# A change to a kernel

A Trainium2 kernel in raw Bass for eight cores. Each change is traced through the code before it is run; then its result is given, and at the end why.

## The inputs

The reference program's inputs, by name, type and shape, before any split over the cores:

~~~text
L0_attn_x: float32 [8, 1024, 256]
L0_attn_Wq_down: float32 [256, 1024]
L0_attn_Wk_down: float32 [256, 1024]
L0_attn_Wv_down: float32 [256, 1024]
L0_attn_Wq_up_c: float32 [64, 8]
L0_attn_Wq_up_e: float32 [64, 8]
L0_attn_Wk_up_c: float32 [64, 8]
L0_attn_Wk_up_e: float32 [64, 8]
L0_attn_Wv_up: float32 [64, 16]
L0_attn_Wc: float32 [256, 256]
L0_ffn_Win: float32 [256, 64]
L0_ffn_bin_: float32 [64]
L0_ffn_W1: float32 [64, 16]
L0_ffn_b1: float32 [64, 16]
L0_ffn_W2: float32 [64, 16]
L0_ffn_b2: float32 [64]
L0_ffn_Wout: float32 [64, 256]
L0_ffn_bout: float32 [256]
L0_c: float32 [8, 256]
L0_wmod: float32 [256, 1536]
L1_attn_W_in: float32 [1024, 256]
L1_attn_conv_w: float32 [512, 4]
L1_attn_conv_b: float32 [512]
L1_attn_A_log: float32 [16]
L1_attn_D: float32 [512]
L1_attn_W_x: float32 [96, 512]
L1_attn_W_dt: float32 [512, 64]
L1_attn_b_dt: float32 [512]
L1_attn_W_out: float32 [256, 512]
L1_ffn_W_exp: float32 [256, 1024]
L1_ffn_b_exp: float32 [1024]
L1_ffn_up_weights: float32 [10, 512, 2, 2]
L1_ffn_up_bias: float32 [1024]
L1_ffn_down_weights: float32 [10, 512, 2, 2]
L1_ffn_W_con: float32 [1024, 256]
L1_ffn_b_con: float32 [256]
L1_ffn_down_bias: float32 [256]
L1_c: float32 [8, 256]
L1_wmod: float32 [256, 1536]
~~~

## The kernel

This version passes the check below. Parts that the changes do not touch are left out, as marked.

~~~python
from contextlib import ExitStack
import concourse.bass as bass
from concourse import mybir
P = 128
ALU = mybir.AluOpType
ACT = mybir.ActivationFunctionType
F32 = mybir.dt.float32
BF16 = mybir.dt.bfloat16
I32 = mybir.dt.int32
AX_X = mybir.AxisListType.X
MASKED = -1e30
LN_EPS = 1e-5
HALF = 512
DONE = 10 ** 6
class Count:
    def __init__(self, sem, per, unit=1):
        self.sem, self.per, self.unit, self.made = sem, per, unit, 0
    def step(self, ins):
        self.made += 1
        ins.then_inc(self.sem, self.unit)
    def at(self, n):
        return n * self.unit
class After:
    def __init__(self, count, before):
        self.sem, self.step, self.count, self.before = count.sem, count.step, count, before
    def at(self, n):
        return self.count.at(self.before + n)
def adaln_kernel(nc, t):
    T, C = t["out"].shape
    H, L, DH, DE = 16, 64, 16, 8
    NT, CT, NH = T // P, C // P, T // HALF
    SCALE = float(DH) ** -0.5
    M, J = 64, 16
    DI, TAPS = t["L1_attn_conv_w"].shape
    R = t["L1_attn_W_dtT"].shape[0]
    S = t["L1_attn_A_log"].shape[0]
    DTL = DI // P
    F = t["L1_ffn_W_expT"].shape[0]
    FT = F // P
    LOW, HIGH = P.bit_length() - 1, FT.bit_length() - 1
    LOW_W = sum(FT * 2 ** (lv + 1) for lv in range(LOW))
    PIECES = 3
    PIECE_OF = ((0, 0, 0, 1, 1, 2), (0, 1, 2, 0, 1, 0))
    KROWS = len(PIECE_OF[0]) * DH
    NEAR = KROWS + PIECES
    HG = 4
    UNITS = [(g, half) for g in range(H // HG - 2) for half in range(NH)]
    UNITS += [(g, half) for half in range(NH) for g in range(H // HG - 2, H // HG)]
    BLOCKS = [(g * HG + h, q, k) for g, half in UNITS for q in range(half * NT // NH, (half + 1) * NT // NH)
              for k in range(q + 1) for h in range(HG)]
    PER_CHUNK = 8
    CHUNKS = len(BLOCKS) // PER_CHUNK
    SPARTS = [(h, q, a, min(a + HALF, (q + 1) * P)) for h in range(H) for q in range(NT)
# ... lines 54 to 56 left out
    MAXES, LAG = len(SPARTS) * HG // H, 2
    MAX_PER_STEP, LEAD = 4, 15
    MAX_STEPS = MAXES // MAX_PER_STEP
    STEPS = LEAD + CHUNKS + LAG + 1
    UP_TURNS = H // HG * (MAX_STEPS + 2)
    V_STEP, V_BANKS, UP_STEPS = 0, (4, 5), (10, 12, 14, 16)
    MADE, SSM_LOADS = 8, 9
    J_PE = J - 6
    HRING, URING, ABANKS, OUT_BANKS = 7, 4, (4, 6), (4, 5)
    SCALED, TURN_BANKS, SUM_BANKS = (4,), (0, 1, 2), (3,)
    Z_BANKS, Z_PLACE, Z_STEP = ((2, 3), (0, 1)), 90, 4
    XR = R + 2 * S
    TH, QU = NT // NH, HALF // 2
    FRONT, DBANKS, DOWN_BANKS = ((6, 7), (0, 1)), (4, 5), (2, 3)
    LN_BANKS = {1: FRONT, 2: FRONT, 3: ((0, 1), (6, 7))}
    X_BANK, XD_AT = 5, 58
    XR_BANKS = (FRONT[0], (1, 3))
    FRONT_STEP, RATE, LATE = LEAD + half_ends[-3] + LAG + 3, 2.20, 55
    GIVES_WAY = ((0, 0, 1), (51, 53, 2.0), (64, 86, 2.0), (70, 96, 1.5), (84, 117, 2.5))
    DOWN_PLACE = LATE + 1
    MAX_BANKS = (6, 7, 0, 1, 2, 3)
    def max_bank(n):
        return MAX_BANKS[n % len(MAX_BANKS)] if n < MAXES else MAX_BANKS[n % 2]
    with ExitStack() as ctx:
        def sb(name, shape, dt=F32):
            return ctx.enter_context(nc.sbuf_tensor(name, shape, dt))
        sems = {}
        def ev(name):
            if name not in sems:
                sems[name] = ctx.enter_context(nc.semaphore(name))
            return sems[name]
        counts = []
        def count(name, per, unit=1):
            counts.append((name, Count(ev(name), per, unit)))
            return counts[-1][1]
        PS = ctx.enter_context(nc.psum_tensor("PS", [P, 8, 512], F32))
# ... lines 93 to 128 left out
        X = sb("X", [P, NT, C])
# ... lines 130 to 136 left out
        n_rest = sb("n_rest", [HG * NT, P])
        n_pieces = sb("n_pieces", [HG * NT, PIECES, P], BF16)
        recip = sb("recip", [P, 2, NT])
        c_t = sb("c_t", [P, NT, S])
# ... lines 141 to 152 left out
        ARENA = 25856
        arena = sb("arena", [P, ARENA])
        def part(at, cols, dt=F32, rows=P):
            words = cols if dt == F32 else cols // 2
            assert at + words <= ARENA, (at, words)
            v = arena[0:rows, at:at + words]
            return v if dt == F32 else v.bitcast(dt)
        at = 0
# ... lines 161 to 165 left out
        def flat(tile):
            return tile[:, :, :].rearrange("p a n -> p (a n)")
# ... lines 168 to 170 left out
        MOD_ROWS = ((0, 3), (1, 0), (1, 3))
# ... lines 172 to 179 left out
        V_COLS = NT * H * (DH + 1)
        v_flat = part(16384, V_COLS + 16)
        v_aug = v_flat[:, 0:V_COLS].rearrange("p (i h d) -> p i h d", i=NT, h=H)
        P_AT, P_RING = 16384 + V_COLS + 16, 4
        rope_e, rope_r, qk_rest, pieces = [], [], [], []
        for at in (8192, P_AT):
            rope_e.append(part(at, T))
            rope_r.append(part(at + T, T))
            qk_rest.append(part(at + 2 * T, 2 * T).rearrange("p (e t) -> p e t", e=2))
            pieces.append(part(at + 4 * T, PIECES * 2 * T, BF16).rearrange("p (n e t) -> p n e t", n=PIECES, e=2))
        pT = [part(P_AT + i * PER_CHUNK * P, PER_CHUNK * P) for i in range(P_RING)]
        y_at = part(P_AT + P_RING * PER_CHUNK * P, NT * C).rearrange("p (i c) -> p i c", i=NT)
# ... lines 192 to 197 left out
        at = T * (HRING + 2)
# ... lines 199 to 214 left out
        def qk_psum_c(m):
            return PS[:, (0, 6)[m]:(0, 6)[m] + 2, :].rearrange("p a n -> p (a n)")
        def half_tiles(h):
            return slice(h * NT // NH, (h + 1) * NT // NH)
        def tokens(x, h):
            return x.rearrange("(i p) c -> p i c", p=P)[:, half_tiles(h), :]
        def dram(name, shape, dt=F32):
            return nc.dram_tensor(name, shape, dt, kind="Internal").ap()
        b_d = dram("b_d", (S, T))
        ones_d = dram("ones_d", (P, 384), BF16)
        x_loaded = [count(f"x_loaded_{h}", 1, 16) for h in range(NH)]
        x_stored = [count(f"x_stored_{n}", 1, 16) for n in range(NT // 2)]
        own = {"dve": count("dve_own", None), "pool": count("pool_own", None)}
        norm_ready = count("norm_ready", 1)
        xn_even = count("xn_even", NT // 2)
        xn_odd = count("xn_odd", NT // 2)
        hT_psum = count("hT_psum", NT)
        hT_ready = count("hT_ready", CT * NH)
        qk_psum = count("qk_psum", 6)
        qk_e_read = count("qk_e_read", 2)
        qk_r_read = count("qk_r_read", 2)
        v_psum = count("v_psum", NT)
        v_ready = count("v_ready", NT)
        roped = count("roped", 2)
        piece1 = count("piece1", 4)
        rest1 = count("rest1", 4)
        piece2 = count("piece2", 4)
        piece3 = count("piece3", 4)
        stacks_in = count("stacks_in", 4 * len(PIECE_OF[0]) + 1, 16)
        smax_psum = count("smax_psum", len(SPARTS))
        smax_read = count("smax_read", len(SPARTS))
        negm_ready = count("negm_ready", H // HG)
        negm_T = count("negm_T", H // HG)
        negm_split = count("negm_split", H // HG)
        negm_in = count("negm_in", PIECES * H // HG, 16)
        s_psum = count("s_psum", CHUNKS)
        p_ready = count("p_ready", CHUNKS)
        pv_done = count("pv_done", CHUNKS)
        oT_ready = count("oT_ready", NH * H // HG)
        o_psum = count("o_psum", NH * H // HG)
        o_read = count("o_read", NH * H // HG)
        gated = count("gated", 3)
        w_con_ready = count("w_con_ready", FT // 2)
        x_biased1 = count("x_biased1", NH)
        res_psum = count("res_psum", 2 * NT)
        x_added = count("x_added", 2 * NT)
        def halves(name, per):
            return [count(f"{name}_{h}", per) for h in range(NH)]
        def in_a_row(name, per):
            c = count(name, NH * per)
            return [After(c, h * per) for h in range(NH)]
        yT_psum, yT_ready = in_a_row("yT_psum", CT), in_a_row("yT_ready", CT)
        proj_psum, proj_added = in_a_row("proj_psum", 2), in_a_row("proj_added", 2)
        s0_psum, s0_ready = in_a_row("s0_psum", 1), in_a_row("s0_ready", 1)
# ... lines 269 to 278 left out
        NORMS = ((1, 0), (2, 0), (1, 1), (2, 1), (3, 0), (3, 1))
        def by_norm(name, per):
            c = count(name, len(NORMS) * per)
            return {n: [After(c, NORMS.index((n, h)) * per) for h in range(NH)] for n in (1, 2, 3)}
# ... lines 283 to 301 left out
        last_of = {
            "ln_a0": [(hT_ready, CT * NH)],
            "qkv": [(piece3, 4)],
            "attend": [],
        }
        def begins(eng, name):
            names = list(last_of)
            for c, n in last_of[names[names.index(name) - 1]]:
                eng.wait_ge(c.sem, c.at(n))
        def whole(bank):
            return PS[:, bank, :]
        def pair(bank):
            return PS[:, bank, :].rearrange("p (i c) -> p i c", i=2)
        def half_cols(h):
            return slice(h * HALF, (h + 1) * HALF)
        def due(parts):
            return [[next(steps), steps] for steps in parts]
        def advance(parts, until):
            while True:
                first = min(parts, key=lambda part: part[0])
                if first[0] > until:
                    return
                first[0] = next(first[1], DONE)
        def place(h, p):
            if h:
                return LATE + p
            first, at, rate = [way for way in GIVES_WAY if p >= way[0]][-1]
            return at + rate * (p - first)
        def at_step(st):
            return RATE * (st - FRONT_STEP)
        def own_step(engine, eng, ins):
            o = own[engine]
            o.step(ins)
            eng.wait_ge(o.sem, o.at(o.made))
        ROWS = len(PIECE_OF[0])
        def stack_piece(queue, m, n, e):
            stack = (q_st, k_st)[m]
            for i in range(ROWS):
                if PIECE_OF[m][i] == n:
                    rows = slice(ROWS * e + i, KROWS, 2 * ROWS)
                    stacks_in.step(queue.dma_start(stack[rows], pieces[m][:, n, e, :]))
        block = ctx.enter_context(nc.Block())
        @block.sync
        def _(sp):
            sp.dma_start(cT[:, :, :].rearrange("p l k -> p (l k)"), t["cT"]).then_inc(ev("c_loaded"), 16)
            for k in range(CT):
                sp.dma_start(wmod[0][k][:, 0:2 * C], t["L0_wmod"][k * P:(k + 1) * P, 0:2 * C]).then_inc(
                    ev("mod_a_loads"), 16)
            for h in range(NH):
                x_loaded[h].step(sp.dma_start(x_in[:, half_tiles(h), :], tokens(t["x"], h)))
            for m, n in enumerate("qkv"):
                sp.dma_start(wT[m], t[f"W{n}T"].rearrange("(k p) c -> p k c", p=P)).then_inc(
                    ev(f"{n}_loads"), 16)
            sp.dma_start(cos[:, :], t["cos"]).then_inc(ev("rope_loads"), 16)
            sp.dma_start(sin[:, :], t["sin"]).then_inc(ev("rope_loads"), 16)
            for k in range(CT):
                sp.dma_start(wmod[0][k][:, 2 * C:], t["L0_wmod"][k * P:(k + 1) * P, 2 * C:]).then_inc(ev("mod_loads"), 16)
                sp.dma_start(wmod[1][k], t["L1_wmod"][k * P:(k + 1) * P, :]).then_inc(ev("mod_loads"), 16)
            sp.wait_ge(ev("ones_row_set"), 1)
            sp.dma_start(ones_d, ones_row).then_inc(ev("ones_out"), 16)
            def load(name, dst, src):
                sp.dma_start(dst, src).then_inc(ev(name), 16)
            def by_rows(name):
                return t[name].rearrange("(k p) n -> p k n", p=P)
            load("attn_loads", w_c[:, :, :], by_rows("L0_attn_Wc"))
            load("ffn0_loads", w_in0[:, :, :], by_rows("L0_ffn_Win"))
            load("ffn0_loads", ffn0_rows[:, :], t["ffn0_rows"])
            load("ffn0_loads", bias_out0[:, :], t["L0_ffn_bout"].partition_broadcast(P))
            sp.wait_ge(ev("ones_out"), 16)
            def wait(c, n):
                sp.wait_ge(c.sem, c.at(n))
            wait(piece3, 1)
            for n in range(PIECES):
                stack_piece(sp, 0, n, 0)
            wait(stacks_in, 2 * ROWS)
            stacks_in.step(sp.dma_start(k_st[KROWS:NEAR].rearrange("n h t -> n (h t)"),
                                        ones_d.rearrange("a c -> (a c)").rearrange("(n x) -> n x", n=PIECES)))
            wait(piece3, 3)
            for n in range(PIECES):
                stack_piece(sp, 1, n, 0)
            sp.wait_ge(ev("mod_b_ready"), 2)
            sp.wait_ge(ev("mod_done"), 1)
            load("up_loads", X[:, :, :], by_rows("L1_ffn_W_expT"))
            load("up_loads", low_w[:, :], t["up_low"])
            load("high_loads", high_w[:, 0].rearrange("p l i j a -> p (l i j a)"), t["up_high"])
            load("high_loads", high_w[:, 1].rearrange("p l i j a -> p (l i j a)"), t["down_high"])
            load("high_loads", bexp[:, :], t["b_exp"])
            load("high_loads", up_bias[:, :], t["up_bias"])
            sp.wait_ge(ev("gates_ready"), 1)
            load("down_loads", w_con[:, :, :], by_rows("L1_ffn_W_con"))
            load("down_loads", bias_out1[:, :], t["L1_ffn_b_con"].partition_broadcast(P))
            load("down_loads", dn_bias, t["L1_ffn_down_bias"].partition_broadcast(P))
            load("ssm_loads", a_neg[:, :], t["L1_attn_A_log"].partition_broadcast(P))
            load("ssm_loads", w_in1[:, :, :], by_rows("L1_attn_W_inT"))
            load("ssm_loads", conv_w[:, :, :], by_rows("L1_attn_conv_w"))
            load("ssm_loads", conv_b[:, :], t["conv_b"])
            load("ssm_loads", b_dt[:, :], t["b_dt"])
            load("ssm_loads", d_all[:, :], t["L1_attn_D"].partition_broadcast(P))
            load("ssm_loads", w_x[:, :, 0:R + 2 * S], by_rows("L1_attn_W_xT"))
            load("ssm_loads", w_dt[:, :], t["L1_attn_W_dtT"])
            load("ssm_loads", w_out1[:, :, :], by_rows("L1_attn_W_outT"))
            sp.wait_ge(ev("up_paths"), 1)
            load("down_loads", low_w[:, :], t["down_low"])
            for hg in range(H // HG):
                wait(negm_split, hg + 1)
                for n in range(PIECES):
                    row = KROWS + n
                    negm_in.step(sp.dma_start(
                        q_st[row:row + 1, hg * HG:(hg + 1) * HG].rearrange("n h t -> n (h t)"),
                        n_pieces[:, n, :]))
            for h in range(NH):
                wait(x_rows_ready[h], 1)
                b_out[h].step(sp.dma_start(b_d[:, half_cols(h)], x_rows[R:R + S, half_cols(h)]))
            for h in range(NH):
                wait(b_out[h], 1)
            for s in range(S):
# ... lines 418 to 420 left out
                if s >= 2:
                    wait(u_ready, (s - 1) * DTL)
                bb_in[s % 2].step(sp.dma_start(bb[(s + 1) % 2], b_d[s].partition_broadcast(P)))
        @block.gpsimd
        def _(pool):
# ... lines 426 to 461 left out
            def high_level(x, side, m, scratch, done):
# ... lines 463 to 465 left out
                A, Bh = v[:, :, 0], v[:, :, 1]
                pieces = [(a, slice(a * step, (a + 1) * step)) for a in range(FT // 2 // step)]
                if step == 1:
                    pieces = [(None, slice(0, FT // 2))]
                def tile(half, a):
                    return half[:, :, 0] if a is None else half[:, a]
                def weight(i, j, pairs):
                    i, j = (j, i) if side else (i, j)
                    w = high_w[:, side, m, i, j, pairs]
                    return w.unsqueeze(2).broadcast_to([P, pairs.stop - pairs.start, n])
                t0, t1, t2 = (z[:, 0:FT // 2 * n].rearrange("p (a c) -> p a c", a=FT // 2) for z in scratch)
                def times(to, half, i, j):
                    for a, pairs in pieces:
                        ins = pool.tensor_tensor(to[:, pairs], tile(half, a), weight(i, j, pairs), ALU.mult)
                    return ins
                times(t0, A, 0, 0)
                times(t1, Bh, 0, 1)
                own_step("pool", pool, times(t2, A, 1, 0))
                for a, pairs in pieces:
                    ins = pool.tensor_tensor(tile(A, a), t0[:, pairs], t1[:, pairs], ALU.add)
                own_step("pool", pool, ins)
                own_step("pool", pool, times(t0, Bh, 1, 1))
                for a, pairs in pieces:
                    ins = pool.tensor_tensor(tile(Bh, a), t2[:, pairs], t0[:, pairs], ALU.add)
                ins.then_inc(ev(done), 1)
                steps_done[done] = steps_done.get(done, 0) + 1
                pool.wait_ge(ev(done), steps_done[done])
            steps_done = {}
            pool.wait_ge(ev("gates_ready"), 1)
            pool.wait_ge(ev("attn_loads"), 16)
            gated.step(pool.tensor_tensor(w_c[:, :, :], w_c[:, :, :],
                                          gates[:, 0:1, :].broadcast_to([P, CT, C]), ALU.mult))
            pool.wait_ge(ev("up_loads"), 32)
            paths("up_paths", True)
            pool.wait_ge(ev("ffn0_loads"), 16 * 3)
            own_step("pool", pool, pool.tensor_tensor(bias_out0[:, :], bias_out0[:, :], gates[:, 1, :], ALU.mult))
            gated.step(pool.tensor_tensor(w_out0[:, :], w_out0[:, :], gates[:, 1, :], ALU.mult))
            pool.wait_ge(ev("high_loads"), 64)
            pool.wait_ge(ev("down_loads"), 64)
            pool.wait_ge(ev("up_copied"), FT // 2 + 1)
            paths("down_paths", False)
            pool.wait_ge(ev("down_paths"), 1)
            for m in range(HIGH):
                high_level(X[:, :, :], 0, m, high_t, "up_levels")
            for m in range(HIGH):
                high_level(bexp[:, :].unsqueeze(2), 0, m, [bexp_t[:, i] for i in range(3)], "bias_levels")
            own_step("pool", pool, pool.tensor_tensor(gelu_b[:, :], bexp[:, :], up_bias[:, :], ALU.add))
            own_step("pool", pool, pool.tensor_tensor(bias_out1[:, :], bias_out1[:, :], dn_bias, ALU.add))
            own_step("pool", pool, pool.tensor_tensor(bias_out1[:, :], bias_out1[:, :], gates[:, 3, :], ALU.mult))
            pool.wait_ge(ev("ssm_loads"), 16 * SSM_LOADS)
            gated.step(pool.tensor_tensor(w_out1[:, :, :], w_out1[:, :, :],
                                          gates[:, 2:3, :].broadcast_to([P, DTL, C]), ALU.mult))
            for m in reversed(range(HIGH)):
                high_level(w_con[:, :, :], 1, m, high_t, "down_levels")
            def steps(h):
                yield place(h, 20)
                pool.wait_ge(ln_hT[1][h].sem, ln_hT[1][h].at(CT))
                rows = X[:, half_tiles(h), :]
                x_biased[h].step(pool.tensor_tensor(rows, rows, bias_out0[:, :].unsqueeze(1).broadcast_to([P, TH, C]),
                                                    ALU.add))
                for d in range(DTL):
                    yield place(h, 74 + 3 * d)
                    pool.wait_ge(dt_corr[h].sem, dt_corr[h].at(d + 1))
                    pool.wait_ge(dt_max[h].sem, dt_max[h].at(d + 1))
                    dt = dt_t[:, d, half_cols(h)]
                    dt_sum[h].step(pool.tensor_tensor(dt, dt, sp_c[h][d % 2], ALU.add))
# ... lines 532 to 545 left out
            for h in range(NH):
                pool.wait_ge(ln_hT[3][h].sem, ln_hT[3][h].at(CT))
                rows = X[:, half_tiles(h), :]
                x_biased1.step(pool.tensor_tensor(rows, rows, bias_out1[:, :].unsqueeze(1).broadcast_to([P, TH, C]),
                                                  ALU.add))
        @block.scalar
        def _(act):
            A = nc.scalar.activation
# ... lines 554 to 561 left out
                act.wait_ge(hT_psum.sem, hT_psum.at((g + 1) * NT // NH))
                for k in range(CT):
                    hT_ready.step(A(hT[:, k, g * HALF:(g + 1) * HALF], PS[:, 2 * k + g, :], ACT.Identity,
                                    bias=mod_b[:, 0, 1, k:k + 1], scale=mod_b[:, 0, 0, k:k + 1]))
            act.wait_ge(hT_ready.sem, hT_ready.at(CT * NH))
            begins(act, "qkv")
            def first_piece(u):
                m, e = divmod(u, 2)
                if e:
                    act.wait_ge(roped.sem, roped.at(m + 1))
                    src = rope_e[m]
                else:
                    act.wait_ge(qk_psum.sem, qk_psum.at(3 * m + 1))
                    src = qk_psum_c(m)
                piece1.step(A(pieces[m][:, 0, e], src, ACT.Copy))
            def second_piece(u):
                m, e = divmod(u, 2)
                act.wait_ge(rest1.sem, rest1.at(u + 1))
                piece2.step(A(pieces[m][:, 1, e], qk_rest[m][:, e], ACT.Copy))
            first_piece(0)
            second_piece(0)
            first_piece(1)
            first_piece(2)
            second_piece(1)
            second_piece(2)
            act.wait_ge(ev("ones_out"), 16)
            act.wait_ge(piece3.sem, piece3.at(2))
            for n in range(PIECES):
                stack_piece(act, 0, n, 1)
            first_piece(3)
            second_piece(3)
            act.wait_ge(stacks_in.sem, stacks_in.at(2 * ROWS))
            act.wait_ge(piece3.sem, piece3.at(4))
            for n in range(PIECES):
                stack_piece(act, 1, n, 1)
            act.wait_ge(ev("mod_done"), 1)
            A(gates[:, :, :].rearrange("p g c -> p (g c)"), PS[:, 0:2, :].rearrange("p a n -> p (a n)"),
              ACT.Copy).then_inc(ev("gates_copied"), 1)
            for i in range(NT):
                act.wait_ge(v_psum.sem, v_psum.at(i + 1))
                ins = A(v_aug[:, i, :, 0:DH], PS[:, V_BANKS[i % 2], 0:C].rearrange("p (h d) -> p h d", h=H), ACT.Copy)
                v_ready.step(ins)
            def up_product(r):
                act.wait_ge(ev("up_psum"), r + 1)
                A(X[:, 2 * r:2 * r + 2, :].rearrange("p f c -> p (f c)"), PS[:, 5, :], ACT.Copy).then_inc(
                    ev("up_copied"), 1)
                if r == FT // 2 - 1:
                    A(bexp[:, :], PS[:, 4, 0:FT], ACT.Copy).then_inc(ev("up_copied"), 1)
            def up_turned(r):
                act.wait_ge(ev("up_T"), r + 1)
                A(w_exp[:, r // 2, (r % 2) * HALF:(r % 2 + 1) * HALF], PS[:, 6 + r % 2, :], ACT.Copy).then_inc(
                    ev("w_exp_ready"), 1)
            def wait(c, n):
                act.wait_ge(c.sem, c.at(n))
            def norm_odd(n, h):
                act.wait_ge(ev("mod_b_ready"), 2)
                wait(ln_ready[n][h], 1)
                for i in range(h * TH + 1, (h + 1) * TH, 2):
                    ln_odd[n][h].step(A(normal[n][:, i], X[:, i], ACT.Identity, bias=norm[:, 5, i:i + 1],
                                        scale=norm[:, 4, i:i + 1]))
            def norm_turned(n, h):
                l, kind = n // 2, (n % 2) * 2
                wait(ln_xT[n][h], 1)
                for k in range(CT):
                    ln_hT[n][h].step(A(hT[:, k, half_cols(h)], whole(LN_BANKS[n][h][k]), ACT.Identity,
                                       bias=mod_b[:, l, kind + 1, k:k + 1], scale=mod_b[:, l, kind, k:k + 1]))
# ... lines 628 to 681 left out
            def keep_z(i):
                wait(z_psum, i + 1)
                z_kept.step(A(z_tiles[i], whole(Z_BANKS[i // TH][i % 2]), ACT.Copy))
            def gates_of_x():
                for i in range(TH):
                    yield Z_PLACE + Z_STEP * i + 2
                    keep_z(i)
# ... lines 689 to 701 left out
            def scale_states(s, i):
                n = s * len(SCALED) + SCALED.index(i)
                wait(h_T, s * NT + i + 1)
                if s:
                    wait(y_summed, n - len(SCALED) + 1)
                y_scaled.step(A(scaled_t[SCALED.index(i)], whole(TURN_BANKS[(s * NT + i) % len(TURN_BANKS)]), ACT.Copy,
                                scale=c_t[:, i, s:s + 1]))
# ... lines 709 to 758 left out
        def _(dve):
            V = nc.vector
            def own_(ins):
                own_step("dve", dve, ins)
            def rotated_columns():
                dve.wait_ge(ev("bd_loads"), 16)
                for m in range(2):
                    e = bd[:, m, 16:32].rearrange("p (n two) -> p n two", two=2)
                    r = bd[:, m, 32:48].rearrange("p (n two) -> p n two", two=2)
                    V.tensor_scalar(r[:, :, 0], e[:, :, 1], -1.0, None, ALU.mult).then_inc(ev("bd_ready"), 1)
                    V.tensor_copy(r[:, :, 1], e[:, :, 0]).then_inc(ev("bd_ready"), 1)
            def folded(m):
                dve.wait_ge(ev("fold_psum"), m + 1)
                for k in range(CT):
                    src = PS[:, 4 + 2 * m + k, 0:384].rearrange("p (a n j) -> p a n j", a=8, n=3)
                    for n in range(3):
                        dst = w_qk[:, k, m, n, :].rearrange("p (r a h) -> p h a r", a=8, h=2)
                        for h in range(2):
                            last = V.tensor_copy(dst[:, h], src[:, :, n, DE * h:DE * h + DE])
                last.then_inc(ev("folded"), 1)
            def folded_v():
                dve.wait_ge(ev("fold_psum"), 3)
                V.tensor_copy(w_v[:, :, :].rearrange("p k c -> p (k c)"), PS[:, 5, :]).then_inc(ev("folded"), 1)
            def modulation(first, scales, shifts):
                dst = mod_b[:, :, :, :].rearrange("p l n k -> p (l n) k")[:, first:first + 2 * scales.shape[1], :]
                V.tensor_scalar(dst[:, 0::2], scales, 1.0, None, ALU.add)
                V.tensor_copy(dst[:, 1::2], shifts).then_inc(ev("mod_b_ready"), 1)
            def later_modulations():
                dve.wait_ge(ev("made"), MADE)
                dve.wait_ge(ev("mod_psum"), 2)
                diagonal = ident[:, :].unsqueeze(1).broadcast_to([P, 2 * CT, P])
                for b in range(len(MOD_ROWS)):
                    last = V.tensor_tensor(mod_diag[:, b], mod_rows[:, b], diagonal, ALU.mult)
                own_(last)
                own_(V.tensor_reduce(mod_cols.rearrange("p b n k -> p (b n k)"), mod_diag, AX_X, ALU.add))
                modulation(2, mod_cols[:, :, 1], mod_cols[:, :, 0])
            def clamp_gates():
                dve.wait_ge(ev("gates_copied"), 1)
                own_(V.tensor_scalar(gate_sign, gates[:, :, :], 0.0, 2.0, ALU.is_ge, ALU.mult))
                own_(V.scalar_tensor_tensor(out=gates[:, :, :], in0=gates[:, :, :], scalar=-1.0, in1=gates[:, :, :],
                                            op0=ALU.mult, op1=ALU.max))
                own_(V.tensor_scalar(gates[:, :, :], gates[:, :, :], 0.25, None, ALU.max))
                V.scalar_tensor_tensor(out=gates[:, :, :], in0=gate_sign, scalar=1.0, in1=gates[:, :, :],
                                       op0=ALU.subtract, op1=ALU.mult).then_inc(ev("gates_ready"), 1)
            def inverse_root(ready, rows, chain):
                var, less_half, bits, y, r, less_mean = (norm[:, i, rows] for i in range(6))
                chain(V.tensor_scalar(var, mv[:, rows, 1], LN_EPS, None, ALU.add))
                V.tensor_scalar(less_half, var, -0.5, None, ALU.mult)
                chain(V.tensor_scalar(bits.bitcast(I32), var.bitcast(I32), 1, None, ALU.logical_shift_right))
                chain(V.tensor_scalar(r.bitcast(I32), bits.bitcast(I32), -1.0, float(0x5f3759df),
                                      ALU.mult, ALU.add))
                for _ in range(3):
                    chain(V.tensor_tensor(y, r, r, ALU.mult))
                    chain(V.tensor_tensor(y, y, less_half, ALU.mult))
                    chain(V.scalar_tensor_tensor(out=r, in0=y, scalar=1.5, in1=r, op0=ALU.add, op1=ALU.mult))
                ready.step(V.scalar_tensor_tensor(out=less_mean, in0=mv[:, rows, 0], scalar=-1.0, in1=r,
                                                  op0=ALU.mult, op1=ALU.mult))
            def normalize(x, chain):
                for i in range(NT):
                    last = V.bn_aggr(mv[:, i], bn[:, i])
                chain(last)
                inverse_root(norm_ready, slice(0, NT), chain)
                r = norm[:, 4]
                for i in range(0, NT, 2):
                    xn_even.step(V.tensor_scalar(xn[:, i], x[:, i], mv[:, i, 0:1], r[:, i:i + 1],
                                                 ALU.subtract, ALU.mult))
                dve.wait_ge(xn_even.sem, xn_even.at(NT // 2))
            def normalize_input(chain):
                for h in range(NH):
                    dve.wait_ge(x_loaded[h].sem, x_loaded[h].at(1))
                    for i in range(h * NT // NH, (h + 1) * NT // NH):
                        last = V.bn_stats(bn[:, i], x_in[:, i])
                chain(last)
                dve.wait_ge(ev("mod_psum"), 1)
                columns = PS[:, 3, 0:2 * CT].rearrange("p (n k) -> p n k", k=CT)
                modulation(0, columns[:, 0:1], columns[:, 1:2])
                normalize(x_in, chain)
# ... lines 836 to 843 left out
            def wait(c, n):
                dve.wait_ge(c.sem, c.at(n))
            def add_residuals(n, i, bank):
                wait(res_psum, n * NT + i + 1)
                x_added.step(V.tensor_tensor(X[:, i], X[:, i], PS[:, bank, 0:C], ALU.add))
                if n == 0 and i % TH:
                    wait(x_added, i)
                    V.bn_stats(bn[:, i - 1], X[:, i - 1])
                if n == 0 and i % TH == TH - 1:
                    wait(x_added, i + 1)
                    own_(V.bn_stats(bn[:, i], X[:, i]))
# ... lines 855 to 858 left out
            def times_cos(m):
                wait(qk_psum, 3 * m + 2)
                e = PS[:, (2, 0)[m]:(2, 0)[m] + 2, :].rearrange("p a n -> p (a n)")
                qk_e_read.step(V.tensor_tensor(rope_e[m], e, cos[:, :], ALU.mult))
            def turned(m):
                wait(qk_psum, 3 * m + 3)
                r = PS[:, (4, 2)[m]:(4, 2)[m] + 2, :].rearrange("p a n -> p (a n)")
                qk_r_read.step(V.tensor_tensor(rope_r[m], r, sin[:, :], ALU.mult))
                wait(qk_e_read, m + 1)
                wait(qk_r_read, m + 1)
                roped.step(V.tensor_tensor(rope_e[m], rope_e[m], rope_r[m], ALU.add))
            def rest(u):
                m, e = divmod(u, 2)
                if e:
                    wait(roped, m + 1)
                wait(piece1, u + 1)
                src = rope_e[m] if e else qk_psum_c(m)
                rest1.step(V.tensor_tensor(qk_rest[m][:, e], src, pieces[m][:, 0, e], ALU.subtract))
            def third_piece(u):
                m, e = divmod(u, 2)
                wait(piece2, u + 1)
                wait(rest1, u + 1)
                piece3.step(V.tensor_tensor(pieces[m][:, 2, e], qk_rest[m][:, e], pieces[m][:, 1, e],
                                            ALU.subtract))
            rest(0)
# ... lines 884 to 897 left out
            clamp_gates()
            wait(piece3, 4)
            def spread_w2():
                dve.wait_ge(ev("made"), MADE)
                dve.wait_ge(ev("ffn0_loads"), 16 * 3)
                for j in range(J_PE):
                    last = V.tensor_scalar(diag_w2[:, j], ident[:, :], w2[:, j:j + 1], None, ALU.mult)
                last.then_inc(ev("diag_ready"), 1)
            begins(dve, "attend")
            def row_maxima(n):
                h, q, a, z = SPARTS[n]
                wait(smax_psum, n + 1)
                smax_read.step(V.tensor_reduce(slots[:, h * NT + q, a // HALF:a // HALF + 1],
                                               PS[:, max_bank(n), 0:z - a], AX_X, ALU.max))
            def split_maxima(hg):
                wait(smax_read, (hg + 1) * MAXES)
                negm_ready.step(V.tensor_reduce(negm[:, :], slots[:, hg * HG * NT:(hg + 1) * HG * NT, :],
                                                AX_X, ALU.max, negate=True))
                wait(negm_T, hg + 1)
                if hg:
                    wait(negm_in, PIECES * hg)
                rows = PS[0:HG * NT, 6, 0:P]
                own_(V.tensor_copy(n_pieces[:, 0], rows))
                own_(V.tensor_tensor(n_rest[:, :], rows, n_pieces[:, 0], ALU.subtract))
                own_(V.tensor_copy(n_pieces[:, 1], n_rest[:, :]))
                negm_split.step(V.tensor_tensor(n_pieces[:, 2], n_rest[:, :], n_pieces[:, 1], ALU.subtract))
            def outputs_to_sbuf(n):
                wait(pv_done, half_ends[n] + 1)
                if n:
                    wait(o_psum, n)
                oT_ready.step(V.tensor_copy(oT[0], PS[:, 4, :]))
            def divide(n):
                hg, half = UNITS[n]
                wait(o_psum, n + 1)
                o = PS[:, 5, :].rearrange("p (i h d) -> p i h d", i=4, h=HG)
                own_(V.reciprocal(o_rec, o[:, :, :, DH]))
                for i in range(4):
                    ins = V.tensor_tensor(
                        y_at[:, 4 * half + i, hg * HG * DH:(hg + 1) * HG * DH].rearrange("p (h d) -> p h d", h=HG),
                        o[:, i, :, 0:DH], o_rec[:, i, :].unsqueeze(2).broadcast_to([P, HG, DH]), ALU.mult)
                o_read.step(ins)
            def residuals(h, psum, added, source):
                for p in range(2):
                    rows = slice(h * TH + 2 * p, h * TH + 2 * p + 2)
                    wait(psum, p + 1)
                    added.step(V.tensor_tensor(X[:, rows, :], source[:, rows, :], pair(FRONT[h][p]), ALU.add))
                wait(added, 2)
                for i in range(h * TH, (h + 1) * TH):
                    last = V.bn_stats(bn[:, i], X[:, i])
                own_(last)
            def norm_half(n, h):
                for i in range(h * TH, (h + 1) * TH):
                    last = V.bn_aggr(mv[:, i], bn[:, i])
                own_(last)
                inverse_root(ln_ready[n][h], half_tiles(h), own_)
                for i in range(h * TH, (h + 1) * TH, 2):
                    ln_even[n][h].step(V.tensor_scalar(normal[n][:, i], X[:, i], mv[:, i, 0:1], norm[:, 4, i:i + 1],
                                                       ALU.subtract, ALU.mult))
            def times_d(h, i):
                wait(d_psum[h], i + 1)
                d_read[h].step(V.tensor_tensor(y_s[:, h * TH + i], whole(DBANKS[i % 2]), d_all[:, :], ALU.mult))
# ... lines 959 to 1021 left out
            def down_weights():
                for r in range(FT // 2):
                    yield DOWN_PLACE + 5 * r + 2
                    dve.wait_ge(ev("down_psum"), r + 1)
                    w_con_ready.step(V.tensor_tensor(w_con[:, 2 * r:2 * r + 2, :], pair(DOWN_BANKS[r % 2]),
                                                     gates[:, 3:4, :].broadcast_to([P, 2, C]), ALU.mult))
# ... lines 1028 to 1044 left out
            ADDED = [i for i in range(NT) if i not in SCALED]
            def add_y(s, i):
                n = s * len(ADDED) + ADDED.index(i)
                wait(h_T, s * NT + i + 1)
                if s:
                    wait(y_added, n - len(ADDED) + 1)
                y_added.step(V.scalar_tensor_tensor(out=y_s[:, i], in0=whole(TURN_BANKS[(s * NT + i) % len(TURN_BANKS)]),
                                                    scalar=c_t[:, i, s:s + 1], in1=y_s[:, i],
                                                    op0=ALU.mult, op1=ALU.add))
# ... lines 1054 to 1066 left out
            AHEAD = len(ADDED) - 1
# ... lines 1068 to 1092 left out
        def _(pe):
            mm, tr = nc.tensor.matmul, nc.tensor.transpose
            def modulation(out, l, kind, k):
                for kk in range(CT):
                    c = kind * C + k * P
                    last = mm(out, wmod[l][kk][:, c:c + P], cT[:, l, kk:kk + 1], start=(kk == 0), stop=(kk == CT - 1))
                return last
            KINDS = (1, 0, 4, 3)
# ... lines 1101 to 1107 left out
            def fold(m, out):
                w = 32 if m == 2 else 48
                for k in range(CT):
                    for a in range(8):
                        last = mm(out(k)[:, a * w:(a + 1) * w], wT[m][:, a, k * P:(k + 1) * P], bd[:, m, 0:w],
                                  start=True, stop=True)
                return last
            def turn_xn(g):
                for i in range(g * NT // NH, (g + 1) * NT // NH):
                    c = (xn_even, xn_odd)[i % 2]
                    pe.wait_ge(c.sem, c.at(i // 2 + 1))
                    for k in range(CT):
                        last = tr(PS[:, 2 * k + g, (i % 4) * P:(i % 4 + 1) * P],
                                  xn[:, i, k * P:(k + 1) * P], ident[:, :])
                    hT_psum.step(last)
# ... lines 1123 to 1132 left out
            def wait(c, n):
                pe.wait_ge(c.sem, c.at(n))
# ... lines 1135 to 1166 left out
            def values(i):
                if i == 0:
                    pe.wait_ge(ev("folded"), 3)
                if i >= 2:
                    wait(v_ready, i - 1)
                for k in range(CT):
                    last = mm(PS[:, V_BANKS[i % 2], 0:C], hT[:, k, i * P:(i + 1) * P], w_v[:, k, :],
                              start=(k == 0), stop=(k == CT - 1))
                v_psum.step(last)
            def up_product(r):
                if r == 0:
                    wait(v_ready, NT)
                    pe.wait_ge(ev("up_paths"), 1)
                    pe.wait_ge(ev("gates_copied"), 1)
                    pe.wait_ge(ev("high_loads"), 64)
                else:
                    pe.wait_ge(ev("up_copied"), r)
                for f in (2 * r, 2 * r + 1):
                    mm(PS[:, 4, f:f + 1], path[:, f, :], bexp[:, f:f + 1], start=True, stop=True)
                    last = mm(PS[:, 5, (f % 2) * C:(f % 2 + 1) * C], path[:, f, :], X[:, f, :], start=True, stop=True)
                last.then_inc(ev("up_psum"), 1)
            def turn_up(r):
                if r == 0:
                    pe.wait_ge(ev("up_levels"), HIGH)
                    pe.wait_ge(ev("down_levels"), HIGH)
                    wait(negm_split, H // HG)
                if r >= 2:
                    pe.wait_ge(ev("w_exp_ready"), r - 1)
                k, f0 = r // 2, (r % 2) * 4
                for f in range(4):
                    last = tr(PS[:, 6 + r % 2, f * P:(f + 1) * P], X[:, f0 + f, k * P:(k + 1) * P], ident[:, :])
                last.then_inc(ev("up_T"), 1)
            def down_product(r):
                if r == 0:
                    pe.wait_ge(ev("down_paths"), 1)
                if r >= 2:
                    wait(w_con_ready, r - 1)
                for f in (2 * r, 2 * r + 1):
                    last = mm(PS[:, DOWN_BANKS[r % 2], (f % 2) * C:(f % 2 + 1) * C], path[:, f, :], w_con[:, f, :],
                              start=True, stop=True)
                last.then_inc(ev("down_psum"), 1)
            begins(pe, "attend")
            wait(rest1, 4)
            wait(stacks_in, 4 * len(PIECE_OF[0]) + 1)
            pe.wait_ge(ev("gates_copied"), 1)
            pe.wait_ge(ev("mod_b_ready"), 2)
            def scores_for_max(n):
                h, q, a, z = SPARTS[n]
                if n % MAXES == 0 and n:
                    wait(negm_split, n // MAXES)
                ring = len(MAX_BANKS) if n < MAXES else 2
                if n >= ring:
                    wait(smax_read, n - ring + 1)
                bank = max_bank(n)
                diag = z == (q + 1) * P
                last = mm(PS[:, bank, 0:z - a], q_st[0:KROWS, h, q * P:(q + 1) * P], k_st[0:KROWS, h, a:z],
                          start=True, stop=not diag)
                if diag:
                    last = mm(PS[:, bank, z - a - P:z - a], identb[:, :], mask_qk[:, :], start=False, stop=True)
                smax_psum.step(last)
            def scores(g, part_of):
                if g >= 2 and part_of == 0:
                    wait(p_ready, g - 1)
                for n in range(part_of * PER_CHUNK // 2, (part_of + 1) * PER_CHUNK // 2):
                    h, q, k = BLOCKS[PER_CHUNK * g + n]
                    o = PS[:, 2 * (g % 2) + n // 4, (n % 4) * P:(n % 4 + 1) * P]
                    last = mm(o, k_st[0:NEAR, h, k * P:(k + 1) * P], q_st[0:NEAR, h, q * P:(q + 1) * P],
                              start=True, stop=k < q)
                    if k == q:
                        last = mm(o, identb[:, :], mask_kq[:, :], start=False, stop=True)
                if part_of:
                    s_psum.step(last)
            def turn(n):
                wait(oT_ready, n + 1)
                if n:
                    wait(o_read, n)
                for i in range(4):
                    last = tr(PS[:, 5, i * P:(i + 1) * P], oT[0][:, i * P:(i + 1) * P], ident[:, :])
                o_psum.step(last)
# ... lines 1246 to 1262 left out
            def norm_half(n, h):
                for i in range(h * TH, (h + 1) * TH):
                    wait((ln_even, ln_odd)[i % 2][n][h], (i - h * TH) // 2 + 1)
                    for k in range(CT):
                        last = tr(PS[:, LN_BANKS[n][h][k], (i - h * TH) * P:(i - h * TH + 1) * P],
                                  normal[n][:, i, k * P:(k + 1) * P], ident[:, :])
                ln_xT[n][h].step(last)
            def turn_x(h, i):
                if i >= 2:
                    wait(d_read[h], i - 1)
                at = (h * TH + i) * P
                for d in range(DTL):
                    last = tr(PS[:, DBANKS[i % 2], d * P:(d + 1) * P], xs[:, d, at:at + P], ident[:, :])
                d_psum[h].step(last)
            def steps(h):
# ... lines 1278 to 1317 left out
                for i in range(TH):
                    rows = slice(M * (i // 2), M * (i // 2) + M)
                    last = mm(PS[:, FRONT[h][i // 2], (i % 2) * C:(i % 2 + 1) * C], g0[h][rows, (i % 2) * P:(i % 2 + 1) * P],
                              w_out0[rows, :], start=True, stop=True)
                    if i % 2:
                        ffn0_psum[h].step(last)
# ... lines 1324 to 1365 left out
            def gate_of_x(i):
                if i % TH >= 2:
                    wait(z_kept, i - 1)
                elif i < TH:
                    wait(w_con_ready, FT // 2)
                else:
                    wait(dt_max[1], DTL)
                for k in range(CT):
                    last = mm(whole(Z_BANKS[i // TH][i % 2]), hT[:, k, i * P:(i + 1) * P], w_in1[:, k, DI:2 * DI],
                              start=(k == 0), stop=(k == CT - 1))
                z_psum.step(last)
            def gates_of_x():
                for i in range(TH):
                    yield Z_PLACE + Z_STEP * i
                    gate_of_x(i)
            def down_weights():
                for r in range(FT // 2):
                    yield DOWN_PLACE + 5 * r
                    down_product(r)
            parts = due([steps(h) for h in range(NH)] + [down_weights(), gates_of_x()])
            for st in range(STEPS):
# ... lines 1387 to 1396 left out
                if g in unit_starts:
                    wait(negm_in, PIECES * (UNITS[unit_starts.index(g)][0] + 1))
                for part_of in range(2):
                    if 0 <= g < CHUNKS:
# ... lines 1401 to 1418 left out
            def sum_states(s, i):
                n, bank = s * len(SCALED) + SCALED.index(i), SUM_BANKS[SCALED.index(i)]
                if s == 0:
                    mm(whole(bank), ident[:, :], y_s[:, i], start=True, stop=False)
                wait(y_scaled, n + 1)
                y_summed.step(mm(whole(bank), ident[:, :], scaled_t[SCALED.index(i)], start=False, stop=(s == S - 1)))
            def turned_used(n):
                s, i = divmod(n, NT)
                before = len([x for x in SCALED if x < i])
                if i in SCALED:
                    wait(y_scaled, s * len(SCALED) + before + 1)
                else:
                    wait(y_added, s * (NT - len(SCALED)) + i - before + 1)
# ... lines 1432 to 1493 left out
CORES = 8
_TRANSPOSED = {
# ... lines 1496 to 1499 left out
_COLUMNS = {"conv_b": "L1_attn_conv_b", "b_dt": "L1_attn_b_dt", "up_bias": "L1_ffn_up_bias", "b_exp": "L1_ffn_b_exp"}
_AS_THEY_COME = [
# ... lines 1502 to 1505 left out
def low_levels(weights, low, down):
# ... lines 1507 to 1511 left out
    for lv in (reversed(range(low)) if down else range(low)):
        s = 2 ** lv
        bit = (p >> lv) & 1
        if down:
            a = np.arange(size // (2 * s))[None, None, :]
            pair = (f * (size // (2 * s)) + a) * s + p % s
            both = [weights[lv][pair, bit, h] for h in range(2)]
            levels.append(np.stack(both, axis=3).reshape(size, -1))
        else:
            r = np.arange(s)[None, None, :]
            pair = ((f * size + p) >> (lv + 1)) * s + r
            both = [weights[lv][pair, h, bit] for h in range(2)]
            levels.append(np.stack(both, axis=2).reshape(size, -1))
    return np.concatenate(levels, axis=1)
def high_levels(weights, low):
    size = 2 ** low
    w = weights[low:].reshape(weights.shape[0] - low, -1, size, 2, 2)
    return w.transpose(2, 0, 3, 4, 1).reshape(size, -1)
def kernel(**inputs):
# ... lines 1531 to 1536 left out
    def give(name, a):
        a = np.ascontiguousarray(a)
        arrays[f"in_{name}"] = a
        t[name] = nc.dram_tensor(f"in_{name}", a.shape, _mybir.dt.from_np(a.dtype), kind="ExternalInput").ap()
# ... lines 1541 to 1543 left out
    for core in range(CORES):
# ... lines 1545 to 1554 left out
    for name, source in _COLUMNS.items():
        give(name, np.asarray(inputs[source]).reshape(-1, P).T)
    rows = [np.asarray(inputs[f"L0_ffn_{n}"]) for n in ("bin_", "b2", "W1", "b1", "W2", "Wout")]
    rows = np.concatenate([r.reshape(r.shape[0], -1) for r in rows], axis=1)
    give("ffn0_rows", np.concatenate([rows, rows], axis=0))
    up = [[np.asarray(inputs[f"L0_attn_{n}"]) for n in names] for names in
          (("Wq_up_c", "Wq_up_e"), ("Wk_up_c", "Wk_up_e"), ("Wv_up",))]
    L, DE = up[0][0].shape
# ... lines 1563 to 1574 left out
    T, DE = x.shape[1], 8
    inv = (1.0 / np.float32(10000.0) ** (np.arange(0, DE, 2, dtype=np.float32) / np.float32(DE))).astype(np.float32)
    angle = (np.arange(T, dtype=np.float32)[:, None] * inv[None, :]).astype(np.float32)
    rows = np.repeat(np.concatenate([angle, angle], axis=1).T, 16, axis=0)
    give("cos", np.cos(rows).astype(np.float32))
    give("sin", np.sin(rows).astype(np.float32))
    t["out"] = nc.dram_tensor("out_0", x.shape[1:], _mybir.dt.float32, kind="ExternalOutput").ap()
    adaln_kernel(nc, t)
    r = _run(nc, [{**arrays, **o} for o in own], core_ids=list(range(CORES)))
    return np.stack([r.results[core]["out_0"] for core in range(CORES)])
~~~

## The check

Each version is built for the chip and then run in the instruction-level simulator with its race detector on. The run must end, and the outputs must be finite and agree with the reference within bounds. A version can fail by a data race, a semaphore race, a deadlock, NaN or inf, wrong values, a read of memory that it has not written, or a refusal by the build. The simulator fills memory that was never written with NaN and refuses most reads of bytes that still belong to an earlier tile.

## Change 1, to the kernel above

~~~diff
--- before.py
+++ after.py
@@ -491,6 +491,13 @@
                 steps_done[done] = steps_done.get(done, 0) + 1
                 pool.wait_ge(ev(done), steps_done[done])
             steps_done = {}
+            pool.wait_ge(piece3.sem, piece3.at(2))
+            for n in range(PIECES):
+                stack_piece(pool, 0, n, 1)
+            pool.wait_ge(stacks_in.sem, stacks_in.at(2 * ROWS))
+            pool.wait_ge(piece3.sem, piece3.at(4))
+            for n in range(PIECES):
+                stack_piece(pool, 1, n, 1)
             pool.wait_ge(ev("gates_ready"), 1)
             pool.wait_ge(ev("attn_loads"), 16)
             gated.step(pool.tensor_tensor(w_c[:, :, :], w_c[:, :, :],
@@ -584,16 +591,8 @@
             first_piece(2)
             second_piece(1)
             second_piece(2)
-            act.wait_ge(ev("ones_out"), 16)
-            act.wait_ge(piece3.sem, piece3.at(2))
-            for n in range(PIECES):
-                stack_piece(act, 0, n, 1)
             first_piece(3)
             second_piece(3)
-            act.wait_ge(stacks_in.sem, stacks_in.at(2 * ROWS))
-            act.wait_ge(piece3.sem, piece3.at(4))
-            for n in range(PIECES):
-                stack_piece(act, 1, n, 1)
             act.wait_ge(ev("mod_done"), 1)
             A(gates[:, :, :].rearrange("p g c -> p (g c)"), PS[:, 0:2, :].rearrange("p a n -> p (a n)"),
               ACT.Copy).then_inc(ev("gates_copied"), 1)
~~~

### Trace

1. Hunk 1 (gpsimd, after `steps_done = {}`): adds waits on `piece3` at 2, `stacks_in` at `2 * ROWS` and `piece3` at 4, with six `stack_piece(pool, 0, n, 1)` DMAs into `q_st` and six `stack_piece(pool, 1, n, 1)` into `k_st`. Hunk 2 (scalar): removes the same twelve DMAs and their waits, plus `act.wait_ge(ev("ones_out"), 16)`.

2. Rows. `ROWS` is 6, `KROWS` 96. `slice(ROWS * e + i, KROWS, 12)` gives for e=1, i=0 rows 6, 18, ..., 90; for i=5 rows 11, ..., 95. SP's e=0 starts at rows 0 to 5. The two queues' rows are disjoint, eight rows per DMA, as before the change.

3. `stacks_in` counts. Its steps are 6 from SP (q), 6 from pool (q), 1 for the ones rows, 6 from SP (k) and 6 from pool (k): 25, equal to `4 * len(PIECE_OF[0]) + 1`. Can another increment meet the wait at 12, value 192? SP issues its 13th kind of step only after `wait(stacks_in, 2 * ROWS)`, and pool issues k pieces only after its own wait at 12. Only the twelve q DMAs can form 192. PE's wait at 25 needs all 400. Each DMA adds 16, as the Trainium skill's DMA page requires, and only full sums are waited for.

4. Sources. Who writes `pieces[0][:, 0..2, 1]` before the pool DMA? ScalarE writes n=0 and n=1, VectorE writes n=2. `third_piece(u)` has `wait(piece2, u + 1)` and `wait(rest1, u + 1)`; `rest(u)` has `wait(piece1, u + 1)`. So `piece3` at 2 carries both ScalarE writes of u=1, and `piece3` at 4 carries those of u=3. Moving the issuer off ScalarE loses no source ordering.

5. Deadlock? Pool now stops for `piece3` at 4 before `gates_ready`. In the printed VectorE tail `clamp_gates()` is followed by `wait(piece3, 4)`. The old ScalarE stream waited for `piece3` at 4 before signalling `gates_copied`, and `clamp_gates` waits for that. The passing run thus needed all third pieces before the gates, so pool waits for nothing that depends on its later `gated` or `up_paths`. SP's wait at 12 is met by pool after `piece3` at 2. No cycle shows.

6. ScalarE now reaches the gate copy earlier. Does it read banks 0 and 1 too soon? `act.wait_ge(ev("mod_done"), 1)` remains. PE's lines that fill the banks are left out, but that event remains the producer's signal. Its next write is `v_aug` at arena words 16384 to 18575. `pieces[0]` ends at 8192 + 4096 + 3072 = 15360, and `rope_e[1]` starts at 18576, so outstanding stack DMAs read neither. `second_piece(3)` waits for `rest1` at 4, which follows `roped` at 2, so the rotary work is complete too.

7. Later overwrites of `pieces[1]` (words 22672 to 25743): `y_at` starts at 18576 + 4096 = 22672, the same place. VectorE writes it after `o_psum`, which follows PE's attention, which waits for `stacks_in` at 25. `pT` at 18576 to 22671 is overwritten only after scores, behind the same wait. Closed by `wait(stacks_in, 4 * len(PIECE_OF[0]) + 1)`.

8. The dropped `ones_out` wait. It covered the DMA from `ones_row` to `ones_d`. The reader of `ones_d` is the `k_st[KROWS:NEAR]` DMA on SP, behind `sp.wait_ge(ev("ones_out"), 16)`; that use stays ordered. Could `ones_row` share bytes with `q_st`? If so, pool's q DMAs could write while SP's DMA still reads, a data race, since neither printed pool wait carries `ones_out`. The placement of both tiles and the early pool lines are left out, so this stays an open risk and not a shown fault.

9. Legality. A DMA from the gpsimd queue is software-generated. Source and destination are both SBUF, with no transpose; the skill's DMA page ties only transpose to the hardware queues. Each source spans 128 partitions with 2048-byte rows, few descriptors. Contention with VectorE's shared port could delay the descriptors but changes no order. Neighbouring pool instructions `gated` touch `w_c`, not the stacks.

10. Weighing. Counts, source ordering, overwrites and progress all close on printed lines. The riskiest new access is the pool read of ScalarE's pieces, closed by `wait(piece2, u + 1)` ahead of `piece3`. The residual doubt is the removed `ones_out` wait: a data race if `ones_row` aliases `q_st`. The forecast is a pass, with that reservation.

Verdict before the run: it passes the check (chance of passing: 57 in 100).

### Result

The version failed with a data race.

~~~text
RaceCondition: Single-core race (core 0)
WRITE(arena) without proper synchronization with prior op READ(arena) that updates ones_out to 16, but this WRITE only waited on ones_out >= 0. Both are SDMA packets (numbered per (queue, engine) ring, over the whole run, in the order their producers registered them): prior is packets on HWDGE queue of SP (qSPDynamicHW) engines 0,1,2,3,4,5,6,7,8,9,10,11,12,13,14,15 (#14 on engine 0); current is packets on SWDGE queue 0 (qPoolDynamic) engines 0,1,2,3,4,5,6,7 (#0 on engine 0): different DMA queues, and nothing but a waited semaphore orders packets across queues. Remedy: wait the earlier DMA's se [cut]
Prior Instruction I-67 :  SP DMACopy wait:S[ones_row_set]>=1 out=[dt.bfloat16@ones_d_set:[[384, 128], [1, 384]]] in=[dt.bfloat16@arena_set+8192:[[51712, 128], [1, 384]]] queue=qSPDynamicHW mode=Copy oob_is_err=True cce_op=AluOpType.bypass single_packet=False ant_dge_precooked=True  update:S[ones_out]+=16
Current Instruction I-186 :  PL DMACopy wait:S[piece3]>=2 out=[dt.bfloat16@arena_set+310272:[[620544, 8], [1024, 16], [1, 1024]]] in=[dt.bfloat16@arena_set+25600:[[51712, 128], [1, 1], [1, 1024]]] queue=qPoolDynamic mode=Copy oob_is_err=True cce_op=AluOpType.bypass single_packet=False ant_dge_precooked=False  update:S[stacks_in]+=16
~~~

## Trying a fix

Step 8 left this open. The message settles it: I-67 is SP's `ones_d` copy reading `ones_row` in the arena, and I-186 is pool's first `stack_piece(pool, 0, n, 1)`, whose only wait is `piece3` at 2. The removed `ones_out` wait at 16 has to stand before the pool's DMAs.

~~~diff
--- before.py
+++ after.py
@@ -492,4 +492,5 @@
                 pool.wait_ge(ev(done), steps_done[done])
             steps_done = {}
+            pool.wait_ge(ev("ones_out"), 16)
             pool.wait_ge(piece3.sem, piece3.at(2))
             for n in range(PIECES):
~~~

With `ones_out` at 16 waited for on the pool queue, the read by I-67 has ended before any of the pool's twelve stack writes. SP issues that copy before its own first `piece3` wait, so no cycle arises, and no count changes. The second pool batch follows in the same stream. The remaining risk is another ordering the ScalarE queue used to carry, in left-out pool or ScalarE lines, such as arena reuse before `stacks_in` is complete. Chance of passing: 77 in 100.

The patched version stopped with an error in the simulator.

~~~text
RuntimeError: Attempt to update semaphore #123 stacks_in in software dma but it must start at 0 and instead its value is 96
~~~

### A second try, on top of the first

The data race is gone; a second fault that it hid now shows. The message says that a software DMA updates `stacks_in`, which must start at 0 but holds 96. SP's six `stack_piece(sp, 0, n, 0)` copies add 6 * 16 = 96 to it before pool's first `stack_piece(pool, 0, n, 1)`. The Trainium skill's DMA page asks for a dedicated semaphore that is 0 at its first DMA use. The change put a software queue on a semaphore that hardware queues share. Pool's copies, all with e = 1, need their own count of 12; `stacks_in` keeps SP's 6 + 1 + 6 = 13. SP and pool must then wait for 6 on each in place of 12, and PE for 13 and 12 in place of 25.

~~~diff
--- before.py
+++ after.py
@@ -241,5 +241,6 @@
         piece2 = count("piece2", 4)
         piece3 = count("piece3", 4)
-        stacks_in = count("stacks_in", 4 * len(PIECE_OF[0]) + 1, 16)
+        stacks_in = count("stacks_in", 2 * len(PIECE_OF[0]) + 1, 16)
+        stacks_in_pool = count("stacks_in_pool", 2 * len(PIECE_OF[0]), 16)
         smax_psum = count("smax_psum", len(SPARTS))
         smax_read = count("smax_read", len(SPARTS))
@@ -340,5 +341,5 @@
                 if PIECE_OF[m][i] == n:
                     rows = slice(ROWS * e + i, KROWS, 2 * ROWS)
-                    stacks_in.step(queue.dma_start(stack[rows], pieces[m][:, n, e, :]))
+                    (stacks_in, stacks_in_pool)[e].step(queue.dma_start(stack[rows], pieces[m][:, n, e, :]))
         block = ctx.enter_context(nc.Block())
         @block.sync
@@ -374,5 +375,6 @@
             for n in range(PIECES):
                 stack_piece(sp, 0, n, 0)
-            wait(stacks_in, 2 * ROWS)
+            wait(stacks_in, ROWS)
+            wait(stacks_in_pool, ROWS)
             stacks_in.step(sp.dma_start(k_st[KROWS:NEAR].rearrange("n h t -> n (h t)"),
                                         ones_d.rearrange("a c -> (a c)").rearrange("(n x) -> n x", n=PIECES)))
@@ -496,5 +498,6 @@
             for n in range(PIECES):
                 stack_piece(pool, 0, n, 1)
-            pool.wait_ge(stacks_in.sem, stacks_in.at(2 * ROWS))
+            pool.wait_ge(stacks_in.sem, stacks_in.at(ROWS))
+            pool.wait_ge(stacks_in_pool.sem, stacks_in_pool.at(ROWS))
             pool.wait_ge(piece3.sem, piece3.at(4))
             for n in range(PIECES):
@@ -1208,5 +1211,6 @@
             begins(pe, "attend")
             wait(rest1, 4)
-            wait(stacks_in, 4 * len(PIECE_OF[0]) + 1)
+            wait(stacks_in, 2 * len(PIECE_OF[0]) + 1)
+            wait(stacks_in_pool, 2 * len(PIECE_OF[0]))
             pe.wait_ge(ev("gates_copied"), 1)
             pe.wait_ge(ev("mod_b_ready"), 2)
~~~

Only pool now updates `stacks_in_pool`, so it is 0 at the first software copy. Each seventh increment is issued after its own queue has waited for the first six, so it is ordered after the increments that the other queue's wait counts. One semaphore more is used, and no wait is circular. Left-out lines could still use the old total of 25, or reuse arena bytes under an order that ScalarE's removed waits gave; neither looks likely. Chance of passing: 80 in 100.

The patched version passed the check.

The run confirms the `ones_out` wait and the split count together; it was not made on a chip. The patch cures both faults and keeps all twelve DMAs on pool. The waits for six on each count ask for what the wait for twelve asked for, so no more order is added there. The second try's words "hardware queues share" fit the kernel before the change; in the changed version SP's is the only hardware queue that steps `stacks_in`. The forecast's doubt about left-out lines did not come true. No other printed place needs mending.

## Why change 1 failed

Two rules decide the case. Across queues only a waited completion semaphore orders two DMAs, as the first message and the Trainium skill's DMA page have it. Before the change `act.wait_ge(ev("ones_out"), 16)` protected the q pieces; SP's own q pieces kept their wait.

The second rule was hidden behind the race: the semaphore that a software DMA updates must be at 0 at that queue's first use of it. Before the change both issuers, SP and ScalarE, were hardware queues, so one shared `stacks_in` served.

A chip is exposed to the race too. If the write landed before the read, `ones_d` would take q data into `k_st[KROWS:NEAR]`. How often the timing allows that was not run, nor what a chip does with the shared count.

The trace in hindsight. Step 8 found the right place, stated the exact hazard and then left it as an open risk. Step 10 weighed it as residual doubt and forecast a pass. Its sentence that the counts close on printed lines is false, since `stacks_in` is not at 0 at pool's first DMA. It also named the wrong access as the riskiest: what raced was pool's write of `q_st`, not its read of the pieces.

The printed code spoke against that. No printed ScalarE line reads `ones_d`, yet the stream held `act.wait_ge(ev("ones_out"), 16)` just ahead of its `piece3` wait and `stack_piece(act, 0, n, 1)`. SP likewise waits before its first q piece, although its read of `ones_d` comes only after `wait(stacks_in, 2 * ROWS)`. Both positions guard the write of `q_st` against the read of `ones_row`.

Step 7 checked later overwrites of the sources but not earlier readers under the destination. The k pieces were covered in the failing version, since the pool's wait for twelve `stacks_in` steps includes SP's q pieces, issued after SP's `ones_out` wait. Step 8's clause that neither printed pool wait carries `ones_out` is therefore not true of the `stacks_in` wait. It holds where the race lies, since `piece3` at 2 is the only added wait ahead of the q pieces.

The second fault was in no step. Step 3 recounted the totals of `stacks_in` and the 16 per DMA, and step 9 named the gpsimd DMAs software-generated, but neither asked what value the semaphore has when the first of them updates it. The patched version gives the pool a count of its own.

In step 6, `v_aug` itself ends at word 18559; 18575 is the end of `v_flat` with its 16 spare words, which changes no conclusion.

To carry over. When DMAs move to another queue, carry over each wait that ordered them, unless the new queue already has that order by another wait. A deleted wait on an event whose data that engine never reads probably protects the destination's earlier reader, and needs a printed replacement before it is let go. When the new queue is a software one, its DMAs also need a semaphore that is at 0 when the first of them updates it. One that no other queue updates is the simple way, with the waits on the old total split to match.
